# Gated cross-attention phase: how the low-order key operand is formed on all partitions and handed from the Pool engine to the matmul

A Trainium2 kernel in raw Bass, reviewed for correctness before it was run.

## The reference

~~~python
import numpy as np
import jax
import jax.numpy as jnp
def _softmax(x, axis=-1):
    return jax.nn.softmax(x, axis=axis)
def _gelu(x):
    return jax.nn.gelu(x, approximate=True)
def _silu(x):
    return jax.nn.silu(x)
def _sigmoid(x):
    return jax.nn.sigmoid(x)
def _layernorm(x, axis=-1, eps=1e-05):
    m = jnp.mean(x, axis=axis, keepdims=True)
    v = jnp.var(x, axis=axis, keepdims=True)
    return (x - m) / jnp.sqrt(v + eps)
def _scatter_add(tgt, idx, src, axis=0):
    return tgt.at[idx].add(src)
def _segment_sum(src, seg, n):
    return jax.ops.segment_sum(src, seg, n)
kernel_name = 'mk_flamingo_gated_d2_seqx_r8_79eb75'
def setup_inputs(seed: int=0):
    np.random.seed(seed)
    _w = jnp.asarray
    def _rec_inputs():
        import jax
        import jax.numpy as jnp
        _rk = jax.random.key(seed)
        x = 0.0003765 + 1 * jax.random.normal(jax.random.fold_in(_rk, 1), (16, 128, 256), jnp.float32)
        _lenS = 128 - jax.random.randint(jax.random.fold_in(_rk, 7), (16,), 0, max(1, 128 // 4) + 1, jnp.int32)
        _lenS2 = 128 - jax.random.randint(jax.random.fold_in(_rk, 8), (16,), 0, max(1, 128 // 4) + 1, jnp.int32)
        _ctx_2048P = jax.random.normal(jax.random.fold_in(_rk, 11), (16, 16, 256), jnp.float32)
        _ctx_2048c = jax.random.dirichlet(jax.random.fold_in(_rk, 511), 0.3 * jnp.ones((16,), jnp.float32), (16, 128))
        _ctx_2048t = jnp.einsum('bsk,bkd->bsd', _ctx_2048c, _ctx_2048P)
        _ctx_2048t = _ctx_2048t * jax.lax.rsqrt(jnp.mean(jnp.square(_ctx_2048t)) + 1e-12) * 0.953939
        ctx_2048 = -0.000292821 + 1.00034 * (_ctx_2048t + 0.3 * jax.random.normal(jax.random.fold_in(_rk, 611), (16, 128, 256), jnp.float32))
        _g = jax.random.normal(jax.random.fold_in(_rk, 9001), (2, 2), jnp.float32)
        _g = jnp.sign(_g) * jnp.maximum(jnp.abs(_g), 1.0) + (_g == 0) * 1.0
        g_xattn = _g[0]
        g_ffn = _g[1]
        return (x, ctx_2048, g_xattn, g_ffn)
    x, ctx_2048, g_xattn, g_ffn = _rec_inputs()
    def _L0_xattn_setup():
        import jax, jax.numpy as jnp
        import numpy as np
        key = jax.random.key(seed)
        k1, k2, k3, k4, k5 = jax.random.split(key, 5)
        B, D_MODEL, L = (2, 128, 256)
        HEAD_DIM = 8
        H = D_MODEL // HEAD_DIM
        return {'k': jax.random.normal(k1, (B, D_MODEL, L), dtype=jnp.float32), 'v': jax.random.normal(k2, (B, D_MODEL, L), dtype=jnp.float32), 'q': jax.random.normal(k3, (B, D_MODEL, L), dtype=jnp.float32), 'ssm_kernel': jax.random.normal(k4, (H, L), dtype=jnp.float32), 'D': jax.random.normal(k5, (H,), dtype=jnp.float32), 'head_dim': HEAD_DIM}
    _L0_xattn_all = _L0_xattn_setup()
    _L0_xattn_in = {k: v for k, v in _L0_xattn_all.items() if k in ('ssm_kernel', 'D')}
    del _L0_xattn_all
    def _L0_ffn_setup():
        import jax, jax.numpy as jnp
        import numpy as np
        B, S, D = (2, 256, 256)
        E = 8
        TOPK = 2
        H_SHARED = 1024
        H_ROUTED = 128
        STD = 0.02
        key = jax.random.key(seed)
        ks = jax.random.split(key, 7)
        return {'x': jax.random.normal(ks[0], (B, S, D), jnp.float32), 'w12': jax.random.normal(ks[1], (E, 2 * H_ROUTED, D), jnp.float32) * STD, 'w3': jax.random.normal(ks[2], (E, D, H_ROUTED), jnp.float32) * STD, 'router_w': jax.random.normal(ks[3], (E, D), jnp.float32) * STD, 'expert_bias': jnp.zeros((E,), jnp.float32), 'sw1': jax.random.normal(ks[4], (H_SHARED, D), jnp.float32) * STD, 'sw2': jax.random.normal(ks[5], (H_SHARED, D), jnp.float32) * STD, 'sw3': jax.random.normal(ks[6], (D, H_SHARED), jnp.float32) * STD}
    _L0_ffn_all = _L0_ffn_setup()
    _L0_ffn_in = {k: v for k, v in _L0_ffn_all.items() if k in ('w12', 'w3', 'router_w', 'expert_bias', 'sw1', 'sw2', 'sw3')}
    del _L0_ffn_all
    def _L1_xattn_setup():
        import jax, jax.numpy as jnp
        import numpy as np
        HIDDEN = 256
        NUM_HEADS = 16
        HEAD_DIM = HIDDEN // NUM_HEADS
        CHUNK = 128
        SCALE = HEAD_DIM ** (-0.5)
        def _chunked_causal_attention(q, k, v):
            B, H, S, D = q.shape
            n_chunks = S // CHUNK
            kc = k.reshape(B, H, n_chunks, CHUNK, D).transpose(2, 0, 1, 3, 4)
            vc = v.reshape(B, H, n_chunks, CHUNK, D).transpose(2, 0, 1, 3, 4)
            j0s = jnp.arange(n_chunks) * CHUNK
            q_idx = jnp.arange(S)[:, None]
            k_off = jnp.arange(CHUNK)[None, :]
            out0 = jnp.zeros_like(q)
            m0 = jnp.full((B, H, S, 1), -jnp.inf, dtype=q.dtype)
            s0 = jnp.zeros((B, H, S, 1), dtype=q.dtype)
            def step(carry, inputs):
                out, m, s = carry
                kj, vj, j0 = inputs
                scores = jnp.einsum('bhqd,bhkd->bhqk', q, kj) * SCALE
                causal = j0 + k_off > q_idx
                scores = jnp.where(causal[None, None], -jnp.inf, scores)
                chunk_max = scores.max(axis=-1, keepdims=True)
                new_m = jnp.maximum(m, chunk_max)
                exp_old = jnp.exp(m - new_m)
                exp_c = jnp.exp(scores - new_m)
                new_s = s * exp_old + exp_c.sum(axis=-1, keepdims=True)
                out = out * (s / new_s) * exp_old + jnp.einsum('bhqk,bhkd->bhqd', exp_c / new_s, vj)
                return ((out, new_m, new_s), None)
            (out, _, _), _ = jax.lax.scan(step, (out0, m0, s0), (kc, vc, j0s))
            return out
        key = jax.random.key(seed)
        kq, kk, kv = jax.random.split(key, 3)
        B, S = (2, 512)
        return {'query': jax.random.normal(kq, (B, S, HIDDEN), dtype=jnp.float32), 'key': jax.random.normal(kk, (B, S, HIDDEN), dtype=jnp.float32), 'value': jax.random.normal(kv, (B, S, HIDDEN), dtype=jnp.float32)}
    _L1_xattn_all = _L1_xattn_setup()
    _L1_xattn_in = {k: v for k, v in _L1_xattn_all.items() if k in ()}
    del _L1_xattn_all
    def _L1_ffn_setup():
        import jax, jax.numpy as jnp
        import numpy as np
        D = 256
        M = 128
        E = 32
        K = 6
        G = 8
        KG = 4
        SH = 256
        SCALE = 2.5
        def _route(xf, Wr, br):
            T = xf.shape[0]
            s = jax.nn.sigmoid(xf @ Wr.T + br)
            sg = s.reshape(T, G, E // G)
            group_w = jax.lax.top_k(sg, 2)[0].sum(-1)
            top_g = jax.lax.top_k(group_w, KG)[1]
            gmask = jnp.zeros((T, G), bool).at[jnp.arange(T)[:, None], top_g].set(True)
            masked = jnp.where(gmask[:, :, None], sg, 0.0).reshape(T, E)
            idx = jax.lax.top_k(masked, K)[1]
            w = jnp.take_along_axis(s, idx, axis=1)
            w = w / (w.sum(-1, keepdims=True) + 1e-20)
            return (idx, w * SCALE)
        key = jax.random.key(seed)
        ks = jax.random.split(key, 7)
        w = 0.02
        return {'hidden_tensor': jax.random.normal(ks[0], (2, 256, D), dtype=jnp.float32), 'Wr': jax.random.normal(ks[1], (E, D), dtype=jnp.float32) * w, 'br': jax.random.normal(ks[2], (E,), dtype=jnp.float32) * w, 'W1': jax.random.normal(ks[3], (E, M, D), dtype=jnp.float32) * w, 'W2': jax.random.normal(ks[4], (E, D, M), dtype=jnp.float32) * w, 'Ws1': jax.random.normal(ks[5], (SH, D), dtype=jnp.float32) * w, 'Ws2': jax.random.normal(ks[6], (D, SH), dtype=jnp.float32) * w}
    _L1_ffn_all = _L1_ffn_setup()
    _L1_ffn_in = {k: v for k, v in _L1_ffn_all.items() if k in ('Wr', 'br', 'W1', 'W2', 'Ws1', 'Ws2')}
    del _L1_ffn_all
    return {'x': x, 'ctx_2048': ctx_2048, 'g_xattn': g_xattn, 'g_ffn': g_ffn, 'L0_xattn_ssm_kernel': _L0_xattn_in['ssm_kernel'], 'L0_xattn_D': _L0_xattn_in['D'], 'L0_ffn_w12': _L0_ffn_in['w12'], 'L0_ffn_w3': _L0_ffn_in['w3'], 'L0_ffn_router_w': _L0_ffn_in['router_w'], 'L0_ffn_expert_bias': _L0_ffn_in['expert_bias'], 'L0_ffn_sw1': _L0_ffn_in['sw1'], 'L0_ffn_sw2': _L0_ffn_in['sw2'], 'L0_ffn_sw3': _L0_ffn_in['sw3'], 'L1_ffn_Wr': _L1_ffn_in['Wr'], 'L1_ffn_br': _L1_ffn_in['br'], 'L1_ffn_W1': _L1_ffn_in['W1'], 'L1_ffn_W2': _L1_ffn_in['W2'], 'L1_ffn_Ws1': _L1_ffn_in['Ws1'], 'L1_ffn_Ws2': _L1_ffn_in['Ws2']}
def reference(x, ctx_2048, g_xattn, g_ffn, L0_xattn_ssm_kernel, L0_xattn_D, L0_ffn_w12, L0_ffn_w3, L0_ffn_router_w, L0_ffn_expert_bias, L0_ffn_sw1, L0_ffn_sw2, L0_ffn_sw3, L1_ffn_Wr, L1_ffn_br, L1_ffn_W1, L1_ffn_W2, L1_ffn_Ws1, L1_ffn_Ws2):
    import jax
    import jax.numpy as jnp
    def _L0_xattn_ref(k, v, q, ssm_kernel, D, head_dim):
        import jax, jax.numpy as jnp
        import numpy as np
        B, HD, L = k.shape
        H = HD // head_dim
        fft_size = 2 * L
        k_ = k.reshape(B, H, head_dim, L)
        v_ = v.reshape(B, H, head_dim, L)
        q_ = q.reshape(B, H, head_dim, L)
        kv = jnp.einsum('bhil,bhjl->bijhl', k_, v_)
        kv_f = jnp.fft.rfft(kv, n=fft_size)
        kernel_f = jnp.fft.rfft(ssm_kernel, n=fft_size)
        y = jnp.fft.irfft(kv_f * kernel_f, n=fft_size)[..., :L]
        out = y + kv * D[None, None, None, :, None]
        out = jnp.einsum('bijhl,bhil->bjhl', out, q_)
        out = jnp.transpose(out, (0, 2, 1, 3)).reshape(B, H * head_dim, L)
        return out.astype(k.dtype)
    def _L0_ffn_ref(x, w12, w3, router_w, expert_bias, sw1, sw2, sw3):
        import jax, jax.numpy as jnp
        import numpy as np
        B, S, D = (2, 256, 256)
        E = 8
        TOPK = 2
        H_SHARED = 1024
        H_ROUTED = 128
        STD = 0.02
        b, s, d = x.shape
        g = x @ sw1.T
        u = x @ sw2.T
        shared_out = jax.nn.silu(g) * u @ sw3.T
        scores = jax.nn.sigmoid(x @ router_w.T)
        selection_scores = scores + expert_bias
        _, top_idx = jax.lax.top_k(selection_scores, TOPK)
        top_scores = jnp.take_along_axis(scores, top_idx, axis=-1)
        top_scores = top_scores / (top_scores.sum(-1, keepdims=True) + 1e-09)
        flat_x = x.reshape(-1, d)
        T = flat_x.shape[0]
        flat_idx = top_idx.reshape(T, TOPK)
        flat_sc = top_scores.reshape(T, TOPK)
        combine = jnp.zeros((T, E), x.dtype).at[jnp.arange(T)[:, None], flat_idx].add(flat_sc)
        h12 = jnp.einsum('td,ehd->teh', flat_x, w12)
        h1, h2 = jnp.split(h12, 2, axis=-1)
        h = jax.nn.silu(h1) * h2
        out_e = jnp.einsum('teh,edh->ted', h, w3)
        routed_out = jnp.einsum('ted,te->td', out_e, combine).reshape(b, s, d)
        return shared_out + routed_out
    def _L1_xattn_ref(query, key, value):
        import jax, jax.numpy as jnp
        import numpy as np
        HIDDEN = 256
        NUM_HEADS = 16
        HEAD_DIM = HIDDEN // NUM_HEADS
        CHUNK = 128
        SCALE = HEAD_DIM ** (-0.5)
        def _chunked_causal_attention(q, k, v):
            B, H, S, D = q.shape
            n_chunks = S // CHUNK
            kc = k.reshape(B, H, n_chunks, CHUNK, D).transpose(2, 0, 1, 3, 4)
            vc = v.reshape(B, H, n_chunks, CHUNK, D).transpose(2, 0, 1, 3, 4)
            j0s = jnp.arange(n_chunks) * CHUNK
            q_idx = jnp.arange(S)[:, None]
            k_off = jnp.arange(CHUNK)[None, :]
            out0 = jnp.zeros_like(q)
            m0 = jnp.full((B, H, S, 1), -jnp.inf, dtype=q.dtype)
            s0 = jnp.zeros((B, H, S, 1), dtype=q.dtype)
            def step(carry, inputs):
                out, m, s = carry
                kj, vj, j0 = inputs
                scores = jnp.einsum('bhqd,bhkd->bhqk', q, kj) * SCALE
                causal = j0 + k_off > q_idx
                scores = jnp.where(causal[None, None], -jnp.inf, scores)
                chunk_max = scores.max(axis=-1, keepdims=True)
                new_m = jnp.maximum(m, chunk_max)
                exp_old = jnp.exp(m - new_m)
                exp_c = jnp.exp(scores - new_m)
                new_s = s * exp_old + exp_c.sum(axis=-1, keepdims=True)
                out = out * (s / new_s) * exp_old + jnp.einsum('bhqk,bhkd->bhqd', exp_c / new_s, vj)
                return ((out, new_m, new_s), None)
            (out, _, _), _ = jax.lax.scan(step, (out0, m0, s0), (kc, vc, j0s))
            return out
        B, S, _ = query.shape
        q = query.reshape(B, S, NUM_HEADS, HEAD_DIM).transpose(0, 2, 1, 3)
        k = key.reshape(B, S, NUM_HEADS, HEAD_DIM).transpose(0, 2, 1, 3)
        v = value.reshape(B, S, NUM_HEADS, HEAD_DIM).transpose(0, 2, 1, 3)
        out = _chunked_causal_attention(q, k, v)
        return out.transpose(0, 2, 1, 3).reshape(B, S, HIDDEN)
    def _L1_ffn_ref(hidden_tensor, Wr, br, W1, W2, Ws1, Ws2):
        import jax, jax.numpy as jnp
        import numpy as np
        D = 256
        M = 128
        E = 32
        K = 6
        G = 8
        KG = 4
        SH = 256
        SCALE = 2.5
        def _route(xf, Wr, br):
            T = xf.shape[0]
            s = jax.nn.sigmoid(xf @ Wr.T + br)
            sg = s.reshape(T, G, E // G)
            group_w = jax.lax.top_k(sg, 2)[0].sum(-1)
            top_g = jax.lax.top_k(group_w, KG)[1]
            gmask = jnp.zeros((T, G), bool).at[jnp.arange(T)[:, None], top_g].set(True)
            masked = jnp.where(gmask[:, :, None], sg, 0.0).reshape(T, E)
            idx = jax.lax.top_k(masked, K)[1]
            w = jnp.take_along_axis(s, idx, axis=1)
            w = w / (w.sum(-1, keepdims=True) + 1e-20)
            return (idx, w * SCALE)
        B, Tlen, C = hidden_tensor.shape
        xf = hidden_tensor.reshape(-1, C).astype(jnp.float32)
        T = xf.shape[0]
        idx, w = _route(xf, Wr, br)
        gate = jnp.zeros((T, E), w.dtype).at[jnp.arange(T)[:, None], idx].add(w)
        def step(acc, ew):
            w1, w2, g = ew
            h = jnp.square(jax.nn.relu(xf @ w1.T)) @ w2.T
            return (acc + g[:, None] * h, None)
        acc, _ = jax.lax.scan(step, jnp.zeros_like(xf), (W1, W2, gate.T))
        moe_out = acc.reshape(B, Tlen, C).astype(hidden_tensor.dtype)
        shared = jnp.square(jax.nn.relu(hidden_tensor @ Ws1.T)) @ Ws2.T
        return shared + moe_out
    x = x + jnp.tanh(g_xattn[0]) * _L0_xattn_ref(ctx_2048, ctx_2048, _layernorm(x, axis=-1), L0_xattn_ssm_kernel, L0_xattn_D, 8)
    x = x + jnp.tanh(g_ffn[0]) * _L0_ffn_ref(_layernorm(x, axis=-1), L0_ffn_w12, L0_ffn_w3, L0_ffn_router_w, L0_ffn_expert_bias, L0_ffn_sw1, L0_ffn_sw2, L0_ffn_sw3)
    x = x + jnp.tanh(g_xattn[1]) * _L1_xattn_ref(_layernorm(x, axis=-1), ctx_2048, ctx_2048)
    x = x + jnp.tanh(g_ffn[1]) * _L1_ffn_ref(_layernorm(x, axis=-1), L1_ffn_Wr, L1_ffn_br, L1_ffn_W1, L1_ffn_W2, L1_ffn_Ws1, L1_ffn_Ws2)
    return x
_drawn_inputs = setup_inputs
def setup_inputs(seed=0):
    import zlib
    import numpy as np
    out = dict(_drawn_inputs(seed))
    spreads = {'g_ffn': (-1.0, 0.6), 'L0_ffn_expert_bias': (0.0, 0.8)}
    factors = {'L0_ffn_w12': 8.0,
     'L0_ffn_w3': 8.0,
     'L0_ffn_router_w': 8.0,
     'L0_ffn_sw1': 8.0,
     'L0_ffn_sw2': 8.0,
     'L0_ffn_sw3': 8.0,
     'L1_ffn_Wr': 8.0,
     'L1_ffn_br': 8.0,
     'L1_ffn_W1': 8.0,
     'L1_ffn_W2': 8.0,
     'L1_ffn_Ws1': 8.0,
     'L1_ffn_Ws2': 8.0}
    for name, (base, spread) in spreads.items():
        noise = np.random.default_rng([zlib.crc32(name.encode()), seed]).standard_normal(out[name].shape)
        drawn = base * np.exp(spread * noise) if base else spread * noise
        out[name] = jnp.asarray(drawn.astype(out[name].dtype))
    for name, factor in factors.items():
        out[name] = (out[name] * factor).astype(out[name].dtype)
    return out
~~~

## The kernel before

This version failed with a data race:

~~~text
RaceCondition: Serialization hazard (Pool instruction with Q7 core 0 writing SBUF partitions 64-79 then Pool instruction with Q7 core 4 writing SBUF partitions 64-79): the earlier instruction is Pool instruction #80 and engine Pool is only synchronized with Pool instructions through #79 when the current instruction issues; two Q7 cores both reading, or both writing, the same 16 SBUF partitions at the same time can corrupt data and hang the Pool engine (seen on trn2 hardware). Make the Pool engine wait for the earlier instruction's completion before it issues the current one.
Earlier instruction:
I-4431 :  PL Memset out=[dt.float32@k_blocks_lo_set+131072:[[2048, 64], [1, 2048]]] mode=Const constant=0  update:S[c_k_lo_zeroed]++1
Current instruction:
I-4435 :  PL TensorTensor wait:S[c_x_hi]>=1 out=[dt.float32r@xn_split_set+64:[[1024, 128], [128, 4], [1, 64]]] in=[dt.float32@xn_c_set:[[512, 128], [1, 256]], dt.float32@xn_split_set:[[1024, 128], [128, 4], [1, 64]]] op=AluOpType.subtract  update:S[c_x_lo]++1
~~~

Parts that the change does not touch are left out, as marked.

~~~python
from contextlib import ExitStack
import concourse.bass as bass
from concourse import mybir
F32 = mybir.dt.float32
F32R = mybir.dt.float32r
BF16 = mybir.dt.bfloat16
ALU = mybir.AluOpType
ACT = mybir.ActivationFunctionType
AX_X = mybir.AxisListType.X
P = 128
NB = 16
D = 256
T = NB * P
NH0, HD0 = 16, 8
NH1, HD1 = 16, 16
E0, E1 = 8, 32
U0 = 1024 // P + E0
U1 = E1 + 256 // P
TOP0, TOP1, G1, KG1 = 2, 6, 8, 4
SCALE1 = HD1 ** -0.5
ROUTE_SCALE = 2.5
BLK = 512
NBLK = T // BLK
BPB = BLK // P
EPS = 1e-5
FILL = -1.0e30
TAKEN = -2.0e30
S = 4
# ... lines 29 to 37 left out
def build(nc, x, ctx_win, k_blk, v_rows, g_x, g_f, kpad, d_skip, wu0, rw0, eb0, wu1, rw1, br1,
          ident_c, anti_c, identb_c, causal_c, out):
    top = ExitStack()
    with top:
        def sb(name, shape, dt=F32, ctx=top):
            return ctx.enter_context(nc.sbuf_tensor(name, shape, dt))
        def sem(name):
            return top.enter_context(nc.semaphore(name))
        bank = [top.enter_context(nc.psum_tensor(f"bank{i}", [P, 2, 512], F32)) for i in range(4)]
        def bk(i):
            return bank[i // 2][:, i % 2, :]
        X = sb("X", [P, NB, D])
# ... lines 50 to 59 left out
        gates0 = nc.dram_tensor("gates0", (E0, T), F32, kind="Internal").ap()
        gates1 = nc.dram_tensor("gates1", (E1, T), F32, kind="Internal").ap()
# ... lines 62 to 102 left out
        with pa:
            NG, NQ = NB // BPB, NB
            WIN, COLS, KR = 16, 52, 4
            CW = sb("ctx_windows", [P, NG, 4, 2, 16, WIN], ctx=pa)
            KV = sb("pair_products", [P, KR, 2, 16, COLS], ctx=pa)
            TM = sb("toeplitz", [P, NH0, D], ctx=pa)
            Z = sb("weighted", [P, 2, 2, BPB, 8, NH0 * HD0], ctx=pa)
# ... lines 110 to 117 left out
            s_kt = [sem(f"a_kernel_loaded{i}") for i in range(4)]
            s_kz = sem("a_gap_columns_zeroed")
            s_td = sem("a_table_ready")
            s_kv = sem("a_pairs_ready")
# ... lines 122 to 133 left out
            REDUCE_AT = {2: 0, 3: 1, 4: 2, 5: 3}
            TURN_AT = {5: 0, 6: 1}
            def acc_bank(b):
                return bk(7 if b >= NB - BPB and b % 2 else 6)[:, 0:D]
            with nc.Block() as block:
# ... lines 139 to 165 left out
                def _(pool):
                    pool.memset(mhalf[:], -0.5).then_inc(s_mh, 1)
                    gaps = KV[:].rearrange("p r c n e -> p (r c n) e")[:, :, 41:44]
                    pool.memset(gaps, 0.0).then_inc(s_kz, 1)
                    def ring_free(q):
                        g, hq = q // 4, q % 4
                        if g == 0:
                            pool.wait_ge(s_cq[hq], 16)
                        elif hq == 0:
                            pool.wait_ge(s_cg[g - 1], 16)
                        if q >= KR:
                            pool.wait_ge(s_y, 2 * (q - KR) + 2)
                    def pairs(q):
                        ring_free(q)
                        win = CW[:, q // 4, q % 4].rearrange("p c n w -> p (c n w)")
                        dst = KV[:, q % KR].rearrange("p c n e -> p (c n e)")
                        pool.tensor_tensor(ap_of(dst, 44, [[COLS, 32], [1, 8]]), ap_of(win, 3, [[WIN, 32], [1, 8]]),
                                           ap_of(win, 7, [[WIN, 32], [1, 8]]), ALU.mult)
# ... lines 184 to 208 left out
                def _(act):
# ... lines 210 to 222 left out
                    def squares(q):
# ... lines 224 to 226 left out
                        elif hq == 0:
                            act.wait_ge(s_cg[g - 1], 16)
                        if q >= KR:
                            act.wait_ge(s_y, 2 * (q - KR) + 2)
                        win = CW[:, g, hq].rearrange("p c n w -> p (c n) w")
                        dst = KV[:, q % KR].rearrange("p c n e -> p (c n) e")
                        act.activation(dst[:, :, 0:8], win[:, :, 3:11], ACT.Square).then_inc(s_sq, 1)
                    def normed(g):
# ... lines 235 to 251 left out
                    squares(3)
                    for q in range(NQ - KR):
                        squares(q + KR)
                        if q % 4 == 1:
                            normed(q // 4 + 1)
# ... lines 257 to 260 left out
                def _(pe):
# ... lines 262 to 268 left out
                    def convolve(g, hq, half):
# ... lines 270 to 278 left out
                        for hh in range(4):
                            h = 4 * hq + hh
                            o = ap_of(bank[n % 3][:, hh // 2, :], 256 * (hh % 2), [[64, BPB], [1, COLS]])
                            def moving(c):
                                return KV[:, q % KR, c, 4 * hh:4 * hh + 4, :]
                            if half == 0:
                                last = pe.matmul(o, TM[:, h, 0:P], moving(1), start=True, stop=True)
# ... lines 286 to 299 left out
                    pe.wait_ge(s_c, 16)
                    pe.wait_ge(s_kz, 1)
                    keep_clock(pe, bk(6), 16)
                    for g in range(NG):
# ... lines 304 to 376 left out
        def feed_forward(tag, E, U, gated, wu, gates, tgcol, route, final):
            WC = 768 if gated else 512
            LA = 1 if gated else 2
            NS = U - E
            KP_ = 2 * U
            NK = 2 * KP_
            PB = 2 * BPB
            pf = ExitStack()
            with pf:
# ... lines 386 to 415 left out
                G = sb(f"G{tag}", [P, S, BLK], F32, pf)
# ... lines 417 to 457 left out
                LAG = LA + 1
                STEP, PREP0 = (2, 10) if gated else (3, 6)
                STAGES = ("t0", "t1", "lt", "lg")
                prep_at = {PREP0 + (4 * (m - 2) + i) * STEP: (m, stage)
                           for m in (2, 3) for i, stage in enumerate(STAGES)}
                PREP_END = PREP0 + 8 * STEP
                GATES_T = (6, 8, KP_ + 1, KP_ + 3) if gated else (3, 3, KP_ - 14, KP_ - 8)
                GATES_COPY = tuple(k + LAG for k in GATES_T) if gated else (4, 4, KP_ - 14 + LAG, KP_ - 8 + LAG)
                GATES_STORE = (6, 8, KP_ + 9, KP_ + 11) if gated else (3, 3, KP_ - 6, KP_)
                ROUTED0, ROUTE0_STEP = (4, 2) if gated else (3, 3)
                ROUTED1 = GATES_T[2] - 2
                ENDS = {(0, 0): KP_ - 2, (0, 1): KP_ - 1}
# ... lines 470 to 826 left out
                        for c in range(2):
                            transposed(0, c)
                        keep_clock(pe, bk(0), 12)
                        pe.wait_ge(s_rw, 2)
                        logits_t(0)
                        for c in range(2):
                            transposed(1, c)
                        logits(0)
                        h_prod(0)
                        logits_t(1)
                        logits(1)
                        for K in range(1, LA):
                            h_prod(K)
                        for K in range(NK):
                            if K + LA < NK:
                                h_prod(K + LA)
                            o_prod(K)
                            if K in prep_at:
                                m, stage = prep_at[K]
                                if stage == "t0":
                                    if m == 2:
                                        pe.wait_ge(s_gc, 2)
                                    else:
                                        pe.wait_ge(s_lgc, 3)
                                    transposed(m, 0)
                                if stage == "t1":
                                    pe.wait_ge(s_l, 2 * m + 1)
                                    transposed(m, 1)
                                if stage == "lt":
                                    logits_t(m)
                                if stage == "lg":
                                    logits(m)
                            for m in range(NBLK):
                                if GATES_T[m] == K:
                                    gates_t(m)
                            if K in out_at:
                                s, i = out_at[K]
                                if s + i == 0:
                                    pe.wait_ge(s_gc, 4)
                                if s + i > 0:
                                    pe.wait_ge(s_xa, 2 * s + i)
                                out_t(0, s, i, prep)
                        pe.wait_ge(s_xa, 4)
                        for s in range(2):
                            for i in range(2):
                                out_t(1, s, i, bk(2 * s + i))
        def top_k(dve, step, pd, rd, m8, n, k):
            for b in range(2 * BPB):
                last = dve.max(m8[:, b, :], pd[:, b, 0:n])
            step(last)
            step(dve.memset(m8[:, :, k:8], FILL))
            yield
            for b in range(2 * BPB):
                last = dve.match_replace(rd[:, b, :], m8[:, b, :], pd[:, b, :], TAKEN)
            step(last)
            yield
        class Route0:
            def __init__(self, ctx, lg, gt, bias, s_ro):
                self.lg, self.gt, self.bias, self.st = lg, gt, bias, Steps(s_ro)
                self.sc = sb("sc0", [P, 2 * BPB, E0], F32, ctx)
                self.pd = sb("pd0", [P, 2 * BPB, E0 + 6], F32, ctx)
                self.rd = sb("rd0", [P, 2 * BPB, E0 + 6], F32, ctx)
                self.m8 = sb("m80", [P, 2 * BPB, 8], F32, ctx)
                self.wt = sb("wt0", [P, 2 * BPB, E0], F32, ctx)
                self.sm = sb("sm0", [P, 2 * BPB], F32, ctx)
                self.rc = sb("rc0", [P, 2 * BPB], F32, ctx)
            def constants(self, dve):
                self.st.up(dve.memset(self.pd[:], FILL))
                dve.wait_ge(self.st.sem, self.st.n)
            def logits(self, dve, src, bs, ready):
                dve.tensor_copy(self.lg[:, bs, :], src).then_inc(ready, 1)
            def gates(self, dve):
                def step(ins):
                    dve.wait_ge(self.st.sem, self.st.up(ins))
                step(dve.tensor_tensor(self.pd[:, :, 0:E0], self.sc[:], self.bias[:].unsqueeze(1).broadcast_to((P, 2 * BPB, E0)), ALU.add))
                yield from top_k(dve, step, self.pd, self.rd, self.m8, E0, TOP0)
                step(dve.tensor_tensor(self.wt[:], self.rd[:, :, 0:E0], self.pd[:, :, 0:E0], ALU.not_equal))
                step(dve.tensor_tensor(self.wt[:], self.wt[:], self.sc[:], ALU.mult))
                step(dve.tensor_reduce(self.sm[:], self.wt[:], AX_X, ALU.add))
                step(dve.tensor_scalar(self.sm[:], self.sm[:], 1e-9, None, ALU.add))
                step(dve.reciprocal(self.rc[:], self.sm[:]))
            def scaled(self, dve, ready):
                dve.tensor_tensor(self.gt[:], self.wt[:], self.rc[:].unsqueeze(2).broadcast_to((P, 2 * BPB, E0)),
                                  ALU.mult).then_inc(ready, 1)
        class Route1:
            def __init__(self, ctx, lg, gt, bias, s_ro):
                self.lg, self.gt, self.bias, self.st = lg, gt, bias, Steps(s_ro)
                self.sc = sb("sc1", [P, 2 * BPB, E1], F32, ctx)
                self.hi = [sb(f"hi1{i}", [P, 2 * BPB, G1], F32, ctx) for i in range(2)]
                self.lo = [sb(f"lo1{i}", [P, 2 * BPB, G1], F32, ctx) for i in range(2)]
                self.gd = sb("gd1", [P, 2 * BPB, G1 + 8 - KG1], F32, ctx)
                self.gr = sb("gr1", [P, 2 * BPB, G1 + 8 - KG1], F32, ctx)
                self.gm = sb("gm1", [P, 2 * BPB, G1], F32, ctx)
                self.pd = sb("pd1", [P, 2 * BPB, E1 + 8 - TOP1], F32, ctx)
                self.rd = sb("rd1", [P, 2 * BPB, E1 + 8 - TOP1], F32, ctx)
                self.m8 = sb("m81", [P, 2 * BPB, 8], F32, ctx)
                self.wt = sb("wt1", [P, 2 * BPB, E1], F32, ctx)
                self.sm = sb("sm1", [P, 2 * BPB], F32, ctx)
                self.rc = sb("rc1", [P, 2 * BPB], F32, ctx)
            def constants(self, dve):
                self.st.up(dve.memset(self.pd[:], FILL))
                self.st.up(dve.memset(self.gd[:], FILL))
                dve.wait_ge(self.st.sem, self.st.n)
            def logits(self, dve, src, bs, ready):
                dve.tensor_tensor(self.lg[:, bs, :], src, self.bias[:].unsqueeze(1).broadcast_to((P, BPB, E1)), ALU.add).then_inc(ready, 1)
            def gates(self, dve):
                st = self.st
                def step(ins):
                    dve.wait_ge(st.sem, st.up(ins))
                q = self.sc[:].rearrange("p b (g k) -> p b g k", k=E1 // G1)
                for i in range(2):
                    a, c = q[:, :, :, 2 * i], q[:, :, :, 2 * i + 1]
                    st.up(dve.tensor_tensor(self.hi[i][:], a, c, ALU.max))
                    st.up(dve.tensor_tensor(self.lo[i][:], a, c, ALU.min))
                dve.wait_ge(st.sem, st.n)
                yield
                for i in range(2):
                    st.up(dve.tensor_tensor(self.lo[i][:], self.lo[i][:], self.hi[i][:], ALU.add))
                st.up(dve.tensor_tensor(self.gm[:], self.hi[0][:], self.hi[1][:], ALU.add))
                dve.wait_ge(st.sem, st.n)
                step(dve.tensor_tensor(self.lo[0][:], self.lo[0][:], self.lo[1][:], ALU.max))
                step(dve.tensor_tensor(self.gd[:, :, 0:G1], self.lo[0][:], self.gm[:], ALU.max))
                yield
                yield from top_k(dve, step, self.gd, self.gr, self.m8, G1, KG1)
                step(dve.tensor_tensor(self.gm[:], self.gr[:, :, 0:G1], self.gd[:, :, 0:G1], ALU.not_equal))
                for k in range(E1 // G1):
                    last = dve.tensor_tensor(self.pd[:, :, 0:E1].rearrange("p b (g k) -> p b g k", k=E1 // G1)[:, :, :, k],
                                             q[:, :, :, k], self.gm[:], ALU.mult)
                step(last)
                yield from top_k(dve, step, self.pd, self.rd, self.m8, E1, TOP1)
                yield
                step(dve.tensor_tensor(self.wt[:], self.rd[:, :, 0:E1], self.pd[:, :, 0:E1], ALU.not_equal))
                step(dve.tensor_tensor(self.wt[:], self.wt[:], self.sc[:], ALU.mult))
                step(dve.tensor_reduce(self.sm[:], self.wt[:], AX_X, ALU.add))
                step(dve.tensor_scalar(self.sm[:], self.sm[:], 1e-20, None, ALU.add))
                step(dve.reciprocal(self.rc[:], self.sm[:]))
                step(dve.tensor_tensor(self.wt[:], self.wt[:], self.rc[:].unsqueeze(2).broadcast_to((P, 2 * BPB, E1)), ALU.mult))
            def scaled(self, dve, ready):
                dve.tensor_scalar(self.gt[:], self.wt[:], ROUTE_SCALE, None, ALU.mult).then_inc(ready, 1)
        feed_forward("f0", E0, U0, True, wu0, gates0, 2, Route0, False)
        pc = ExitStack()
        with pc:
            KLR, KR, SR, DR, PR = 6, 4, 3, 3, 3
            NQ = 4 * NB
            causal = sb("causal", [P, 4, P], BF16, pc)
            identb = sb("identb", [P, P], BF16, pc)
            KM = sb("k_blocks_sb", [P, KLR, 4 * P], ctx=pc)
            K1 = sb("k_blocks_hi", [P, KR, 4 * P], F32R, pc)
            K2 = sb("k_blocks_lo", [P, KR, 4 * P], F32R, pc)
            V = sb("v_slot", [P, 2, NH1, 32], ctx=pc)
            xn = sb("xn_c", [P, 2, D], ctx=pc)
            xs = sb("xn_split", [P, 2, 4, 2, 64], F32R, pc)
            Q1 = sb("q_split_t", [P, 2, 4, P], F32R, pc)
            nmax = sb("max", [P, DR, 4], ctx=pc)
            Ds = sb("shifted_scores", [P, DR, 4, P], ctx=pc)
            PT = sb("probs_t", [P, PR, 4 * P], ctx=pc)
            oT = sb("o_t", [P, 4, P], ctx=pc)
            rden = sb("rden", [P, NH1], ctx=pc)
            ov = sb("o_norm", [P, D], ctx=pc)
            s_r = deviation_sems["c"][2]
            s_sh = shift_sems["c"][1]
            s_kl = s_cq + s_cg[0:2]
            s_vl = [s_cg[2], s_kt[0]]
            LOADED = 16
            s_cc = sem("c_causal_loaded")
            s_kz = sem("c_k_lo_zeroed")
            s_k1 = sem("c_k_hi_ready")
            s_k2 = sem("c_k_lo_ready")
            s_n = sem("c_normed")
            s_hi = sem("c_x_hi")
            s_lo = sem("c_x_lo")
            s_xt = sem("c_x_t")
            s_qt = sem("c_q_ready")
            s_s = sem("c_scores")
            s_m = sem("c_max")
            s_d = sem("c_shifted")
            s_tt = sem("c_turned")
            s_e = sem("c_exp")
            s_pv = sem("c_quads_done")
            s_oe = sem("c_out_t_copied")
            s_ot = sem("c_out_ready")
            s_rc = sem("c_inverse_ready")
            s_sc = sem("c_out_scaled")
            s_xd = sem("c_residual")
            s_sd = sem("c_moments_done")
            def s_bank(n):
                return bk(n % SR)
            x_bank, o_bank, row_bank = bk(3), bk(6), bk(7)
            def turn_bank(n):
                return bk(4 + n % 2)
            with nc.Block() as block:
                @block.sync
                def _(sp):
                    def keys(n):
                        if n >= KLR:
                            sp.wait_ge(s_k2, n - KLR + 1)
                        sp.dma_start(KM[:, n % KLR, :], k_blk[n]).then_inc(s_kl[n % KLR], 16)
                    def vals(b):
                        if b >= 2:
                            sp.wait_ge(s_pv, 4 * (b - 2) + 4)
                        sp.dma_start(V[:, b % 2].rearrange("p h d -> p (h d)"), v_rows[b]).then_inc(s_vl[b % 2], 16)
                    keys(0)
                    keys(1)
                    sp.dma_start(causal[:], causal_c).then_inc(s_cc, 16)
                    sp.dma_start(identb[:], identb_c).then_inc(s_cc, 16)
                    for n in range(2, KLR):
                        keys(n)
                    vals(0)
                    vals(1)
                    for n in range(KLR, NQ):
                        keys(n)
                        if n % 4 == 0 and n // 4 + 1 < NB and n // 4 >= 2:
                            vals(n // 4)
                    vals(NB - 1)
                @block.gpsimd
                def _(pool):
                    pool.memset(K2[64:P, :, :].bitcast(F32), 0.0).then_inc(s_kz, 1)
                    def k_lo(n):
                        pool.wait_ge(s_k1, n + 1)
                        pool.tensor_tensor(K2[0:64, n % KR, :], KM[0:64, n % KLR, :], K1[0:64, n % KR, :].bitcast(F32),
                                           ALU.subtract).then_inc(s_k2, 1)
                    def x_lo(b):
                        pool.wait_ge(s_hi, b + 1)
                        pool.tensor_tensor(xs[:, b % 2, :, 1, :], xn[:, b % 2, :].rearrange("p (q f) -> p q f", q=4),
                                           xs[:, b % 2, :, 0, :].bitcast(F32), ALU.subtract).then_inc(s_lo, 1)
                    k_lo(0)
                    x_lo(0)
                    k_lo(1)
                    deviations(pool, "c", 1)
                    shifts(pool, "c", 1)
                    k_lo(2)
                    k_lo(3)
                    x_lo(1)
                    for n in range(NQ):
                        b, t = n // 4, n % 4
                        if n + KR < NQ:
                            k_lo(n + KR)
                        if t == 3 and b + 2 < NB:
                            x_lo(b + 2)
                        if n == 4 * 10:
                            deviations(pool, "f1", 0)
                @block.tensor
                def _(pe):
                    def queries(b):
                        pe.wait_ge(s_lo, b + 1)
                        if b > 0:
                            pe.wait_ge(s_qt, b)
                        for t in range(4):
                            last = pe.transpose(x_bank[:, t * P:(t + 1) * P],
                                                xs[:, b % 2, t].rearrange("p s f -> p (s f)").bitcast(F32), ident[:])
                        last.then_inc(s_xt, 1)
                    def scores(n):
                        b, t = n // 4, n % 4
                        if n >= SR:
                            pe.wait_ge(s_d, n - SR + 1)
                        pe.matmul(s_bank(n), identb[:], causal[:].rearrange("p h k -> p (h k)"), start=True, stop=False)
                        pe.wait_ge(s_k2, n + 1)
                        if t == 0:
                            pe.wait_ge(s_qt, b + 1)
                        pe.matmul(s_bank(n), Q1[:, b % 2, t, :], K1[:, n % KR, :], start=False, stop=False)
                        pe.matmul(s_bank(n), Q1[:, b % 2, t, :], K2[:, n % KR, :], start=False, stop=True).then_inc(s_s, 1)
                    def turned(n):
                        pe.wait_ge(s_d, n + 1)
                        if n >= 2:
                            pe.wait_ge(s_e, n - 1)
                        for g in range(4):
                            last = pe.transpose(turn_bank(n)[:, g * P:(g + 1) * P], Ds[:, n % DR, g, :], ident[:])
                        last.then_inc(s_tt, 1)
                    def values(n):
                        b, t = n // 4, n % 4
                        pe.wait_ge(s_e, n + 1)
                        if t == 0:
                            pe.wait_ge(s_vl[b % 2], LOADED + 16 * (b // 2 + 1))
                            if b > 0:
                                pe.wait_ge(s_oe, b)
                        for g in range(4):
                            last = pe.matmul(o_bank[32 * g:32 * g + 32, t * P:(t + 1) * P], V[:, b % 2, 4 * t + g, :],
                                             PT[:, n % PR, g * P:(g + 1) * P], start=True, stop=True, skip_group_check=True)
                        last.then_inc(s_pv, 1)
                    def out_rows(b):
                        pe.wait_ge(s_oe, b + 1)
                        if b > 0:
                            pe.wait_ge(s_sc, b)
                        for t in range(4):
                            last = pe.transpose(row_bank[:, t * P:(t + 1) * P], oT[:, t, :], ident[:])
                        last.then_inc(s_ot, 1)
                    keep_clock(pe, bk(0), 20)
                    queries(0)
                    pe.wait_ge(s_cc, 32)
                    pe.wait_ge(s_kz, 1)
                    scores(0)
                    scores(1)
                    for n in range(NQ):
                        b, t = n // 4, n % 4
                        if n + 2 < NQ:
                            scores(n + 2)
                        turned(n)
                        if n > 0:
                            values(n - 1)
                        if t == 0 and b + 1 < NB:
                            queries(b + 1)
                        if t == 2 and b > 0:
                            out_rows(b - 1)
                    values(NQ - 1)
                    out_rows(NB - 1)
                @block.scalar
                def _(act):
                    def k_hi(n):
                        act.wait_ge(s_kl[n % KLR], LOADED + 16 * (n // KLR + 1))
                        if n >= KR:
                            act.wait_ge(s_s, n - KR + 1)
                        act.activation(K1[:, n % KR, :], KM[:, n % KLR, :], ACT.Copy).then_inc(s_k1, 1)
                    def normed(b):
                        act.wait_ge(s_sh, b // (2 * BPB) + 1)
                        if b >= 2:
                            act.wait_ge(s_lo, b - 1)
                        act.activation(xn[:, b % 2, :], X[:, b, :], ACT.Identity, bias=nshift[:, b:b + 1],
                                       scale=rstd[:, b:b + 1]).then_inc(s_n, 1)
                    def x_hi(b):
                        act.wait_ge(s_n, b + 1)
                        if b >= 2:
                            act.wait_ge(s_xt, b - 1)
                        act.activation(xs[:, b % 2, :, 0, :], xn[:, b % 2, :].rearrange("p (q f) -> p q f", q=4),
                                       ACT.Copy).then_inc(s_hi, 1)
                    def q_copy(b):
                        act.wait_ge(s_xt, b + 1)
                        if b >= 2:
                            act.wait_ge(s_s, 4 * (b - 1))
                        act.activation(Q1[:, b % 2].rearrange("p t q -> p (t q)"), x_bank, ACT.Copy, scale=SCALE1).then_inc(s_qt, 1)
                    def probs(n):
                        act.wait_ge(s_tt, n + 1)
                        if n >= PR:
                            act.wait_ge(s_pv, n - PR + 1)
                        act.activation(PT[:, n % PR, :], turn_bank(n), ACT.Exp).then_inc(s_e, 1)
                    def out_copy(b):
                        act.wait_ge(s_pv, 4 * b + 4)
                        if b > 0:
                            act.wait_ge(s_ot, b)
                        act.activation(oT[:].rearrange("p t q -> p (t q)"), o_bank, ACT.Copy).then_inc(s_oe, 1)
                    normed(0)
                    x_hi(0)
                    k_hi(0)
                    normed(1)
                    k_hi(1)
                    q_copy(0)
                    x_hi(1)
                    k_hi(2)
                    k_hi(3)
                    for n in range(NQ):
                        b, t = n // 4, n % 4
                        if t == 1 and b + 1 < NB:
                            q_copy(b + 1)
                        if t == 1 and b > 0:
                            out_copy(b - 1)
                        probs(n)
                        if n + KR < NQ:
                            k_hi(n + KR)
                        if t == 2 and b + 2 < NB:
                            normed(b + 2)
                        if t == 3 and b + 2 < NB:
                            x_hi(b + 2)
                    out_copy(NB - 1)
                @block.vector
                def _(dve):
                    def maxima(n):
                        dve.wait_ge(s_s, n + 1)
                        dve.tensor_reduce(nmax[:, n % DR, :], s_bank(n).rearrange("p (h k) -> p h k", k=P), AX_X, ALU.max).then_inc(s_m, 1)
                    def shifted(n):
                        dve.wait_ge(s_m, n + 1)
                        if n >= DR:
                            dve.wait_ge(s_tt, n - DR + 1)
                        dve.tensor_tensor(Ds[:, n % DR], s_bank(n).rearrange("p (h k) -> p h k", k=P),
                                          nmax[:, n % DR, :].unsqueeze(2).broadcast_to((P, 4, P)), ALU.subtract).then_inc(s_d, 1)
                    def inverse(b):
                        dve.wait_ge(s_ot, b + 1)
                        dve.reciprocal(rden[:], row_bank.rearrange("p (h d) -> p h d", d=32)[:, :, HD1]).then_inc(s_rc, 1)
                    def scaled(b):
                        dve.wait_ge(s_rc, b + 1)
                        dve.tensor_tensor(ov[:].rearrange("p (h d) -> p h d", d=HD1),
                                          row_bank.rearrange("p (h d) -> p h d", d=32)[:, :, 0:HD1],
                                          rden[:].unsqueeze(2).broadcast_to((P, NH1, HD1)), ALU.mult).then_inc(s_sc, 1)
                    def residual(b):
                        dve.wait_ge(s_sc, b + 1)
                        dve.scalar_tensor_tensor(X[:, b, :], ov[:], tg[:, 1:2], X[:, b, :], ALU.mult, ALU.add).then_inc(s_xd, 1)
                    def moments(b):
                        dve.wait_ge(s_xd, b + 1)
                        dve.bn_stats(stats[:, b, :], X[:, b, :]).then_inc(s_sd, 1)
                    maxima(0)
                    shifted(0)
                    variances(dve, "c", 1)
                    negated(dve, "c", 1)
                    for n in range(NQ):
                        b, t = n // 4, n % 4
                        if n + 1 < NQ:
                            maxima(n + 1)
                        if t == 3 and b > 0:
                            inverse(b - 1)
                        if t == 0 and b > 1:
                            moments(b - 2)
                        if n + 1 < NQ:
                            shifted(n + 1)
                        if t == 3 and b > 0:
                            scaled(b - 1)
                            residual(b - 1)
                        if n == 4 * 10 - 2:
                            dve.wait_ge(s_sd, 2 * BPB)
                            variances(dve, "f1", 0)
                    moments(NB - 2)
                    inverse(NB - 1)
                    scaled(NB - 1)
                    residual(NB - 1)
                    moments(NB - 1)
        feed_forward("f1", E1, U1, False, wu1, gates1, 3, Route1, True)
def kernel(**inputs):
    import numpy as np
    import concourse.bacc as bacc
    from concourse.bass_utils import run_bass_kernel_spmd
    a = {k: np.asarray(v) for k, v in inputs.items()}
    x = a["x"].reshape(T, D)
    c = a["ctx_2048"].reshape(T, D)
    windows = c.reshape(4, BPB, NH0, HD0, D)[:, :, :, (5 + np.arange(16)) % HD0, ::-1].reshape(4, BPB, 4, 4, 16, 2, P)
    windows = windows.transpose(0, 6, 2, 5, 3, 1, 4).reshape(4, P, 4, 512)
    heads = c.reshape(NB, P, 4, 4, HD1).transpose(0, 2, 3, 4, 1)
    blocks = np.zeros((NB, 4, 2, 4, HD1, 4, P), np.float32)
    for h in range(4):
        blocks[:, :, :, h, :, h, :] = heads[:, :, None, h]
    blocks = blocks.reshape(NB * 4, P, 4 * P)
    values = np.zeros((NB, P, NH1, 32), np.float32)
    values[:, :, :, :HD1] = c.reshape(NB, P, NH1, HD1)
    values[:, :, :, HD1] = 1.0
    values = values.reshape(NB, P, NH1 * 32)
    kpad = np.zeros((NH0, 384), np.float32)
    kpad[:, P - 1:P - 1 + D] = a["L0_xattn_ssm_kernel"]
    def chunks(w):
        return w.T.reshape(2, P, P).transpose(1, 0, 2).reshape(P, 2 * P)
    sw1, sw2, sw3 = a["L0_ffn_sw1"], a["L0_ffn_sw2"], a["L0_ffn_sw3"]
    w12, w3 = a["L0_ffn_w12"], a["L0_ffn_w3"]
    wu0 = [np.concatenate([chunks(sw1[s:s + P]), chunks(sw2[s:s + P]), sw3[:, s:s + P].T], 1) for s in range(0, 1024, P)]
    wu0 += [np.concatenate([chunks(w12[e][:P]), chunks(w12[e][P:]), w3[e].T], 1) for e in range(E0)]
    W1, W2, Ws1, Ws2 = a["L1_ffn_W1"], a["L1_ffn_W2"], a["L1_ffn_Ws1"], a["L1_ffn_Ws2"]
    wu1 = [np.concatenate([chunks(Ws1[s:s + P]), Ws2[:, s:s + P].T], 1) for s in range(0, 256, P)]
    wu1 += [np.concatenate([chunks(W1[e]), W2[e].T], 1) for e in range(E1)]
    p = np.arange(P)
    bf16 = mybir.dt.np(BF16)
    arrays = {
        "x": x, "ctx_win": windows, "k_blk": blocks, "v_rows": values,
        "g_x": a["g_xattn"], "g_f": a["g_ffn"], "kpad": kpad, "d_skip": a["L0_xattn_D"],
        "wu0": np.stack(wu0), "rw0": a["L0_ffn_router_w"].T, "eb0": a["L0_ffn_expert_bias"],
        "wu1": np.stack(wu1), "rw1": a["L1_ffn_Wr"].T, "br1": a["L1_ffn_br"],
        "ident_c": np.eye(P, dtype=np.float32),
        "anti_c": np.ascontiguousarray(np.eye(P, dtype=np.float32)[::-1]),
        "identb_c": np.eye(P, dtype=np.float32).astype(bf16),
        "causal_c": np.tile(np.where(p[None, :] > p[:, None], -1e30, 0.0), (1, 4)).reshape(P, 4, P).astype(bf16),
    }
    nc = bacc.Bacc("TRN2", target_bir_lowering=False, num_devices=1)
    feeds, aps = {}, []
    for name, v in arrays.items():
        v = np.ascontiguousarray(v)
        feeds[f"in_{name}"] = v
        aps.append(nc.dram_tensor(f"in_{name}", v.shape, mybir.dt.from_np(v.dtype), kind="ExternalInput").ap())
    aps.append(nc.dram_tensor("out_y", (T, D), F32, kind="ExternalOutput").ap())
# ... lines 1288 to 1291 left out
~~~

## The change

The attention phase splits queries and keys into a high and a low float32r part, so that two fast matmuls reproduce an fp32 product. The low key part `K2` is now computed by one Pool subtraction over all 128 partitions, instead of over the first 64 with a one-time zero fill of the rest. This removes the Pool memset that starts at partition 64, together with its semaphore. It also adds the low-query by low-key term to the scores.

~~~diff
--- before.py
+++ after.py
@@ -988,9 +988,8 @@
             s_kl = s_cq + s_cg[0:2]
             s_vl = [s_cg[2], s_kt[0]]
             LOADED = 16
             s_cc = sem("c_causal_loaded")
-            s_kz = sem("c_k_lo_zeroed")
             s_k1 = sem("c_k_hi_ready")
             s_k2 = sem("c_k_lo_ready")
             s_n = sem("c_normed")
             s_hi = sem("c_x_hi")
@@ -1039,12 +1038,11 @@
                             vals(n // 4)
                     vals(NB - 1)
                 @block.gpsimd
                 def _(pool):
-                    pool.memset(K2[64:P, :, :].bitcast(F32), 0.0).then_inc(s_kz, 1)
                     def k_lo(n):
                         pool.wait_ge(s_k1, n + 1)
-                        pool.tensor_tensor(K2[0:64, n % KR, :], KM[0:64, n % KLR, :], K1[0:64, n % KR, :].bitcast(F32),
+                        pool.tensor_tensor(K2[:, n % KR, :], KM[:, n % KLR, :], K1[:, n % KR, :].bitcast(F32),
                                            ALU.subtract).then_inc(s_k2, 1)
                     def x_lo(b):
                         pool.wait_ge(s_hi, b + 1)
                         pool.tensor_tensor(xs[:, b % 2, :, 1, :], xn[:, b % 2, :].rearrange("p (q f) -> p q f", q=4),
@@ -1112,9 +1110,8 @@
                         last.then_inc(s_ot, 1)
                     keep_clock(pe, bk(0), 20)
                     queries(0)
                     pe.wait_ge(s_cc, 32)
-                    pe.wait_ge(s_kz, 1)
                     scores(0)
                     scores(1)
                     for n in range(NQ):
                         b, t = n // 4, n % 4
~~~

## The check

The check is the build for the chip, then a run in the instruction-level simulator with its race detector on. The run must end, and the outputs must be finite and agree with the reference within bounds. The ways it can end:

A. it passes
B. a data race: two accesses to the same memory (SBUF, PSUM or DRAM) that nothing orders, a PSUM bank conflict among them
C. a semaphore race: a wait that different increments can meet, or an increment or clear that is not ordered with a wait and can change what the wait sees
D. deadlock or hang: instructions wait on each other for ever, whether the build finds the cycle, the simulator stops, or the run times out
E. NaN or inf turns up in an output or on the way
F. wrong values: finite, but they differ from the reference by more than the check allows
G. a read of memory that was never written or still holds another tile's data, or an access out of bounds
H. the build refuses the kernel: no space, an operand or instruction that the hardware rules do not allow, or a check of the builder such as low-precision accumulation
I. the chip stops the program with an error

## The review, before the run

**The reported hazard.** The old memset wrote `K2[64:P]`, so Q7 core 0 handled partitions 64-79. The next full-height Pool instruction gave those partitions to core 4. The memset is gone. The Pool instructions visible in this block, `k_lo` and `x_lo`, now both start at partition 0 and cover 128 partitions, so core k always owns 16k to 16k+15. `deviations` and `shifts` are not shown. They work on per-token statistics and very probably span all partitions as well.

**Initialisation of `K2`.** `k_lo(n)` writes all 128 partitions and 512 columns of slot `n % KR`. `scores(n)` runs `pe.wait_ge(s_k2, n + 1)` before its matmuls on `K1` and `K2`. No byte depends on the removed fill, and the shown attention block no longer uses `s_kz`. Reusing the Python name from phase A does no harm.

**Algebra.** `blocks` repeats each key block over its axis of size 2, so partitions 0-63 and 64-127 of `KM` hold the same keys. The transposed `xs` puts query-high on 0-63 and query-low on 64-127. `Q1·K1` gives (qh+ql)·kh, and `Q1·K2` now gives (qh+ql)·kl. The sum is the full product, slightly more accurate than before. Off-diagonal zeros stay 0 − 0 = 0.

**`K2` slot reuse, KR = 4.** `k_lo(n)` waits `s_k1 >= n+1`. `k_hi(n)` waited `s_s >= n-3`, which `scores(n-4)` raises on its last matmul, the one that reads `K2`. This is ordered for all 64 trips.

**`K1` reuse.** `k_hi(n+4)` waits for `scores(n)`, and that waited for `k_lo(n)`. The new reads of `K1[64:P]` are therefore finished first.

**`KM` reuse, KLR = 6.** `keys(n)` waits `s_k2 >= n-5`, so `k_lo(n-6)` has finished reading. `k_hi(n-6)` finished before that. The new reads of `KM[64:P]` fall under the same wait.

**`xs` and `xn`.** `x_lo(b)` waits `s_hi`. `normed(b)` waits `s_lo >= b-1`, and `x_hi(b)` waits `s_xt >= b-1`. Two slots are enough.

**DMA semaphores.** Each of the six `s_kl` has one load in flight, and the wait value is 16 + 16·(n//6+1). `s_cc` receives 32 and is waited at 32. The old run reached `x_lo(0)` after `k_lo(0)`, which supports the `LOADED` offset for slot 0.

**PSUM.**
- Score banks 0-2 are released by `s_d`.
- Bank 3 is released by `s_qt`.
- Banks 4 and 5 are released by `s_e`.
- Bank 6 is released by `s_oe`.
- Bank 7 is released by `s_sc`.
- `start=True` appears only on the causal matmul of each score group. The output quadrants never accumulate.

**Deadlock.** At PE n=0, `queries(1)` needs `x_lo(1)`, which follows `k_lo(3)`. Those need only `k_hi(3)` and `x_hi(1)`, and both precede the ACT loop. Pool stops in `deviations(pool, "c", 1)` until DVE finishes `shifted(0)`, which needs only `k_lo(0)` and `x_lo(0)`. `values(4)` needs `out_copy(0)`, issued at ACT n=5 after `values(3)` at PE n=4. `vals(b)` at SP n=4b waits for 4b−4 finished quads, which need scores only through 4b−2. The wait `s_sd >= 8` at DVE n=38 follows `moments(7)` at n=36. No cycle appears.

**DVE chains.** `s_m`, `s_rc`, `s_sc` and `s_xd` separate each dependent pair. `scaled(b)` rewrites `ov` only after `moments(b-1)` waited on `s_xd`.

**Numerics.** Masked scores near -1e30 become zero after Exp. The diagonal keeps every denominator positive. The added low·low term is unlikely to hurt routing in the second feed-forward.

**Least trust.** The earlier run stopped at the first `x_lo`, so the rest of this block and all of `f1` lie beyond what it reached. The hidden bodies of `deviations` and `shifts`, and the `f1` routing, are the remaining exposure. A second unordered access there would show up only now.

Chances: A 0.79, B 0.08, C 0.02, D 0.03, E 0.01, F 0.04, G 0.01, H 0.02, I 0.00

Forecast: A

## The result

The version passed the check. It also gave the right result on a Trainium2 chip.

## Why

**The hazard in the earlier run.** The tool named a Pool memset with Q7 core 0 writing partitions 64-79, then a `TensorTensor` with core 4 writing the same partitions. The destinations were different tensors, `k_blocks_lo_set` and `xn_split_set`. The clash was therefore over which core serves a partition, not over shared bytes. The memset was `pool.memset(K2[64:P, :, :].bitcast(F32), 0.0)`, and its start at partition 64 gave core 0 that group. No Pool wait separated it from `x_lo(0)`: `s_kz` was waited on only by the tensor engine, and by the message Pool was synchronized with Pool instructions only through #79.

The change deletes the memset. `k_lo` and `x_lo` now both start at partition 0 and cover all 128, so each core keeps its own 16 partitions from one instruction to the next. The passing run, with the race detector on, found no other such pair, including in the helpers whose bodies are left out.

**`K2` is fully written before it is read.** The score matmul reads `K2[:, n % KR, :]` on 128 partitions. `k_lo(n)` now writes `K2[:, n % KR, :]`, and before that matmul `scores(n)` runs `pe.wait_ge(s_k2, n + 1)`. Deleting the memset while keeping the output at `K2[0:64, ...]` would have left partitions 64-127 of `K2` unwritten in this phase (not run).

**The added reads fall under existing waits.** The subtraction now also reads `K1[64:P]` and `KM[64:P]`.
- `K1`: `k_hi(n+4)` waits for `s_s` to reach n+1. `scores(n)` raises that only after it has waited for `k_lo(n)`.
- `KM`: `keys(n)` waits `s_k2` at `n - KLR + 1`, that is n-5, so `k_lo(n-6)` is complete. `k_lo(n-6)` had itself waited for `k_hi(n-6)`.
- `K2`: `k_lo(n)` waits for `k_hi(n)`. For n ≥ 4 that had waited for `scores(n-4)`, the last reader of the slot.

Had `keys(n)` waited only for the scalar engine's copy, the Pool read, at its old width as well as the new one, would have been unordered with the next load (not run).

**The removed semaphore.** Signal, wait and declaration go together. Phase A also binds `s_kz`, to `sem("a_gap_columns_zeroed")`, in the same function. A leftover `pe.wait_ge(s_kz, 1)` would have named that semaphore instead of failing as an undefined name, and would have ordered nothing about `K2` (not run).

**The numbers.** `blocks[:, :, :, h, :, h, :] = heads[:, :, None, h]` fills both halves of the axis of size 2, so partitions 0-63 and 64-127 hold the same keys. The transpose of `xs` puts the high query part on the first half and the low part on the second. With kh and kl the two parts of a key, `K1` contributes (qh+ql)·kh and `K2` contributes (qh+ql)·kl. The old zero fill dropped ql·kl; the new code includes it. Had the second half of `KM` held different data from the first, the widened subtraction would have added a wrong term, and the `K1` matmul would already have been wrong in both versions (not run).

**What is not settled.** The earlier run stopped at the first `x_lo`, so it gives no output to compare. Whether the ql·kl term matters to the check was not measured. The tool's own suggestion, a Pool wait for the earlier instruction, was not run either.

## On a chip

This version also gave the right result on a Trainium2 chip, so for this run the question is closed. In general a simulator pass leaves real timing between the Q7 cores open: the Trainium skill's "GPSIMD Engine Reference" says consecutive Pool instructions are not a barrier between them, and the tool message says the write clash was seen on trn2 hardware. How often a chip would show that clash rests on nothing shown.

## The review in hindsight

The forecast of A was right. Two steps decided it. The first was that `k_lo` and `x_lo` "now both start at partition 0 and cover 128 partitions", which removes the core mapping that the earlier error named. The second was "`k_lo(n)` writes all 128 partitions and 512 columns of slot `n % KR`", which shows that nothing depended on the deleted fill.

It also checked the less obvious cost of the change, the new reads of `K1[64:P]` and `KM[64:P]`, against the reuse waits with counts. It derived from `blocks` that both halves hold the same keys, so the wider subtraction adds the missing low-by-low term.

It marked `deviations`, `shifts` and the `f1` routing as the open exposure. That was fair, and the run closed it.

One step rested on less than it said: that Pool waits in `deviations(pool, "c", 1)` until `shifted(0)` is done. The call order on the vector engine supports it, but the body of `deviations` is left out. It did no harm.

## What to carry to other kernels

When Pool instructions start at different partitions, work out which Q7 core serves each group of 16. Two instructions that write different tensors can still clash over the same partitions unless Pool waits for the earlier one's completion before it issues the later one. When an initialising fill is removed, check that every byte the reader touches is now written under a wait the reader already makes. When an operand is widened, check its new reads against the reuse waits of every source buffer.
